# A change to a kernel

A Trainium2 kernel in raw Bass. Each change is traced through the code before it is run; then its result is given, and at the end why.

## The inputs

From the reference program:

~~~python
kernel_name = 'mk_gnn_resnorm_d4_gnn_r16_b4ee9a'
~~~

The reference program's inputs, by name, type and shape:

~~~text
x: float32 [6250, 128]
src: int32 [200000]
dst: int32 [200000]
edge_attr_3: float32 [200000, 3]
edge_weight1: float32 [200000, 1]
L0_gnn_t_emb: float32 [128]
L0_gnn_g1: float32 [128]
L0_gnn_bn1: float32 [128]
L0_gnn_W1: float32 [128, 128]
L0_gnn_b1: float32 [128]
L0_gnn_Wt1: float32 [128, 128]
L0_gnn_bt1: float32 [128]
L0_gnn_g2: float32 [128]
L0_gnn_bn2: float32 [128]
L0_gnn_W2: float32 [128, 128]
L0_gnn_b2: float32 [128]
L0_gnn_Wt2: float32 [128, 128]
L0_gnn_bt2: float32 [128]
L1_gnn_W: float32 [128, 128]
L1_gnn_att_src: float32 [4, 32]
L1_gnn_att_dst: float32 [4, 32]
L1_gnn_bias: float32 [128]
L2_gnn_Wq: float32 [128, 128]
L2_gnn_bq: float32 [128]
L2_gnn_Wk: float32 [128, 128]
L2_gnn_bk: float32 [128]
L2_gnn_Wv: float32 [128, 128]
L2_gnn_bv: float32 [128]
L2_gnn_We1: float32 [128, 1]
L2_gnn_be1: float32 [128]
L2_gnn_We2: float32 [8, 128]
L2_gnn_be2: float32 [8]
L2_gnn_Wo: float32 [128, 128]
L2_gnn_bo: float32 [128]
L2_gnn_ln_g: float32 [128]
L2_gnn_ln_b: float32 [128]
L3_gnn_W_msg: float32 [256, 128]
L3_gnn_b_msg: float32 [128]
L3_gnn_W_upd: float32 [256, 128]
L3_gnn_b_upd: float32 [128]
~~~

## The kernel

This version passes the check below. Parts that the changes do not touch are left out, as marked.

~~~python
import itertools
import math
from contextlib import ExitStack
import concourse.bass as bass
from concourse import mybir
F32 = mybir.dt.float32
BF16 = mybir.dt.bfloat16
I32 = mybir.dt.int32
ALU = mybir.AluOpType
ACT = mybir.ActivationFunctionType
AX = mybir.AxisListType
P = 128
# ... lines 13 to 18 left out
NB1 = NB + 1
BC = 7
NCH = NB // BC
EP = P
EC = 1568
LAST = E - (EP - 1) * EC
G = 2
# ... lines 26 to 31 left out
BODY = 16
HALF = BODY // 2
# ... lines 34 to 42 left out
ROUND_COLUMNS = 16
TURNS = EC // ROUND_COLUMNS
QJ = 31
Q = QJ * P
SIDE = 8
SUB = 2 * SIDE
# ... lines 49 to 72 left out
class Link:
    def __init__(self, sem):
        self.sem, self.base, self.n, self.turn, self.per = sem, 0, 0, 0, 0
    def loop(self, turn, per):
        self.base += self.n
        self.turn, self.per, self.n = turn, per, 0
    def end(self, turns):
        assert self.n == self.per, (self.n, self.per)
        self.base += turns * self.per
        self.turn, self.per, self.n = 0, 0, 0
    def __call__(self, eng, ins):
        ins.then_inc(self.sem, 1)
        self.n += 1
        eng.wait_ge(self.sem, self.turn * self.per + self.base + self.n)
class Bufs:
    pass
def allocate(nc, ctx, a, out):
# ... lines 90 to 100 left out
    k.sem = phase_sem
# ... lines 102 to 115 left out
    k.ramp = sb("ramp", [P, P])
    k.row = sb("row", [P, 1])
    k.ident = sb("ident", [P, P])
# ... lines 119 to 122 left out
    k.ident_bf = sb("ident_bf", [P, P], BF16)
# ... lines 124 to 145 left out
    room = sb("room", [P, sum(sizes)])
# ... lines 147 to 151 left out
    k.chunk_room = room
# ... lines 153 to 156 left out
    k.psum = [k.psum_pair[i // 2][:, i % 2 * 512:(i % 2 + 1) * 512] for i in range(8)]
# ... lines 158 to 168 left out
    k.dhi, k.mask, k.cell_key = (k.big[0:EP, i * EC:(i + 1) * EC] for i in range(4, 7))
    k.dhi_bf = k.big[0:EP, 7 * EC:7 * EC + EC // 2].bitcast(BF16)
    k.dlo_bf = k.big[0:EP, 7 * EC + EC // 2:8 * EC].bitcast(BF16)
# ... lines 172 to 174 left out
    k.shi_bf = xx[0:EP, 3 * EC:3 * EC + EC // 2].bitcast(BF16)
# ... lines 176 to 188 left out
    k.cells = k.acc[:, 4096:4096 + SUB * P].rearrange("p (r c) -> p r c", c=P)
# ... lines 190 to 206 left out
def load_phase(nc, k):
# ... lines 208 to 210 left out
    link = Link(k.sem("const_step"))
    pattern = k.h[:, :, :].rearrange("p b c -> p (b c)")
    with nc.Block() as block:
        @block.sync
        def _(sp):
            count = [0]
# ... lines 217 to 243 left out
            sp.wait_ge(loaded, count[0])
# ... lines 245 to 261 left out
        def _(dve):
            half = TD // 2
            dve.memset(k.raw_s[96:EP, :], NP).then_inc(padded, 1)
            dve.memset(k.raw_d[96:EP, :], NP).then_inc(padded, 1)
            dve.memset(k.w_f[96:EP, :], 0.0).then_inc(padded, 1)
# ... lines 267 to 282 left out
            dve.tensor_scalar(k.upto[:, :], k.ramp[:, :], k.row[:, 0:1], None, ALU.is_ge).then_inc(k.const, 1)
def fields_phase(nc, k):
    link = Link(k.sem("field_step"))
    with nc.Block() as block:
        @block.vector
        def _(dve):
# ... lines 289 to 291 left out
            dve.tensor_copy(k.dhi_bf, k.shifted)
            link(dve, dve.tensor_copy(k.dhi, k.shifted))
            link(dve, dve.tensor_scalar(k.shifted, k.raw_d, P - 1, None, ALU.bitwise_and))
            dve.tensor_copy(k.dlo_bf, k.shifted)
            link(dve, dve.tensor_scalar(k.mask, k.dhi, float(NB), PAD, ALU.is_ge, ALU.mult))
            link(dve, dve.tensor_tensor(k.dst_rec[:, :, 1], k.shifted, k.mask, ALU.add))
            dve.tensor_scalar(k.src_rec[:, :, 0], k.raw_d, float(NP - 1), None, ALU.min)
            dve.tensor_scalar(k.dst_rec[:, :, 0], k.raw_s, float(NP - 1), None, ALU.min)
            link(dve, dve.tensor_scalar(k.shifted, k.raw_s, 7, None, ALU.arith_shift_right))
            link(dve, dve.tensor_copy(k.shi_bf, k.shifted))
            link(dve, dve.tensor_scalar(k.shifted, k.raw_s, P - 1, None, ALU.bitwise_and))
            link(dve, dve.tensor_scalar(k.mask, k.shi_bf, float(NB), PAD, ALU.is_ge, ALU.mult))
            dve.tensor_tensor(k.src_rec[:, :, 1], k.shifted, k.mask, ALU.add)
            dve.tensor_scalar(k.shi64_bf, k.shi_bf, 64.0, None, ALU.mult)
# ... lines 306 to 330 stand in the diff
    count, base = k.cell_count[0:NB1, :], k.cell_base[0:NB1, :]
    with nc.Block() as block:
        @block.vector
        def _(dve):
            dve.memset(none, 0.0).then_inc(zeroed, 1)
            dve.memset(k.zeros[:, 0:P], 0.0)
            def body(i, first_turn):
                for r in range(2):
# ... lines 339 to 351 stand in the diff
            link(dve, dve.tensor_scalar(col_i, total, float(GE - 1), None, ALU.add))
            link(dve, dve.tensor_scalar(col_i, col_i, GSH, None, ALU.arith_shift_right))
            dve.tensor_copy(col, col_i).then_inc(rounded, 1)
            link(dve, dve.tensor_tensor_scan(base, count, k.zeros[0:NB1, 0:NB1], 0.0, ALU.add, ALU.add))
            link(dve, dve.tensor_tensor(base, base, count, ALU.subtract))
            dve.wait_ge(ended, 1)
            link(dve, dve.tensor_scalar(first, prefix[0:NB1, 0:1], float(GE), None, ALU.mult))
            link(dve, dve.tensor_copy(end, prefix[0:NB, 1:2]))
            dve.tensor_scalar(base, base, first, None, ALU.add)
            dve.tensor_scalar(past, k.loc[0:NB, 0:NG], end, None, ALU.is_ge).then_inc(compared, 1)
            dve.wait_ge(tabled, 1)
            table = k.block_of["src"]
            dve.memset(table[0:1, NG:NG + 1], 0)
            dve.tensor_scalar(table[0:1, 0:512], k.psum[4][0:1, 0:512], float(NB - 1), None, ALU.min)
            dve.tensor_scalar(table[0:1, 512:NG], k.psum[5][0:1, 0:NG - 512], float(NB - 1), None, ALU.min)
# ... lines 367 to 387 stand in the diff
            pe.wait_ge(compared, 1)
            pe.matmul(k.psum[4][0:1, 0:512], k.ones[0:NB, 0:1], past[:, 0:512], start=True, stop=True)
            pe.matmul(k.psum[5][0:1, 0:NG - 512], k.ones[0:NB, 0:1], past[:, 512:NG], start=True, stop=True)\
                .then_inc(tabled, 1)
class Stream:
    def __init__(self, k):
        self.k = k
        self.made, self.turned, self.turn_copied, self.spread, self.ranked, self.added, self.table_copied, \
            self.looked, self.picked, self.slotted = (k.sem("stream_" + n) for n in (
                "made", "turned", "turn_copied", "spread", "ranked", "added", "table_copied", "looked", "picked",
                "slotted"))
# ... lines 399 to 407 stand in the diff
        room = room[:, 256:]
        self.matches = [room[:, m * P:(m + 1) * P] for m in range(4)]
        self.chosen = [room[:, 512 + m * 64:512 + m * 64 + NB1] for m in range(4)]
        room = room[:, 768:]
        take = lambda m: room[:, m * 16:(m + 1) * 16]
        self.rank, self.pick, self.shift_f, self.low_f = (take(m) for m in range(4))
        self.place, self.shift_i, self.low_i = (take(m).bitcast(I32) for m in range(4, 7))
# ... lines 415 to 428 stand in the diff
                    dve.wait_ge(self.picked, i * ROUND_COLUMNS + g * 4)
                for u in range(4):
                    m = g * 4 + u
                    dve.scalar_tensor_tensor(
# ... lines 433 to 468 stand in the diff
                pe.wait_ge(self.ranked, i * ROUND_COLUMNS + g * 4 - 4)
            for u in range(4):
                t = bass.ds(i * ROUND_COLUMNS + g * 4 + u, 1)
                keys = self.key_bank[g % 2][:, u * P:(u + 1) * P]
# ... lines 473 to 489 stand in the diff
                        if not first or g >= 2:
                            pe.wait_ge(self.picked, i * ROUND_COLUMNS + g * 4 - 4)
# ... lines 492 to 500 stand in the diff
            act.wait_ge(self.turned, i * 4 + g + 1)
# ... lines 502 to 519 stand in the diff
        self.spanned, self.placed, self.split, self.chosen, self.used, self.addressed, self.numbered = (
            k.sem("incidence_" + n) for n in ("spanned", "placed", "split", "chosen", "used", "addressed", "numbered"))
        self.link = Link(k.sem("incidence_step"))
        self.loads = [(b * 2, min(2, QJ - b * 2)) for b in range(-(-QJ // 2))]
        self.of_row = k.acc[0:NB, 0:Q]
        acc = k.acc[:, Q:]
        self.table = acc[0:NB, 0:5 * NB]
        acc = acc[:, 256:]
        self.past = acc[0:NB, 0:QC]
        acc = acc[:, 512:]
        self.work = [acc[0:NB, m * 64:m * 64 + NB] for m in range(6)]
        acc = acc[:, 384:]
# ... lines 532 to 539 left out
        self.number, self.valid, self.last, self.value, self.first, self.apart = (
            acc[:, m * 32:m * 32 + QJ] for m in range(6))
# ... lines 542 to 547 left out
    def vector(self, dve):
        k, link = self.k, self.link
        base, count = k.cell_base[0:NB, 0:NB], k.cell_count[0:NB, 0:NB]
        ends_i, ends, spans, upto, whole, shifts = self.work
        ends_i, shifts = ends_i.bitcast(I32), shifts.bitcast(I32)
        table = self.table.rearrange("p (f d) -> p f d", d=NB)
# ... lines 554 to 590 left out
        dve.sem_inc(self.split, 1)
        for b, (j, n) in enumerate(self.loads):
# ... lines 593 to 602 left out
            dve.sem_inc(self.used, 1)
# ... lines 604 to 628 left out
    def tensor(self, pe):
# ... lines 630 to 634 left out
        for b, (j, n) in enumerate(self.loads):
            if b >= 8:
                pe.wait_ge(self.used, b - 7)
# ... lines 638 to 647 left out
    def sync(self, sp):
# ... lines 649 to 651 left out
        with self.nc.allow_non_contiguous_dma(reason="one integer per incidence"):
            sp.dma_start(k.addr_dram.rearrange("j p -> p j"), k.inc_addr[:, :]).then_inc(stored, 16)
        sp.wait_ge(stored, 16)
class Rank:
    def __init__(self, k, key):
        self.k, self.key = k, key
        self.counted, self.summed, self.rounded, self.ended, self.compared, self.tabled, self.tabled_read, \
            self.picked, self.merged = (k.sem(f"{key}_{s}") for s in (
                "counted", "summed", "rounded", "ended", "compared", "tabled", "tabled_read", "picked", "merged"))
        self.link = Link(k.sem(key + "_step"))
        self.spans = [(lo, min(lo + 512, EC)) for lo in range(0, EC, 512)]
        self.cnt = k.tmp[:, 0:NB1]
        self.col_i, self.col = k.st[0:NB, 0, 0:1].bitcast(I32), k.st[0:NB, 0, 1:2]
        self.group = k.loc[0:NB, 0:NG]
# ... lines 666 to 672 stand in the diff
            .then_inc(self.summed, 1)
        pe.wait_ge(self.rounded, 1)
        pe.matmul(ps[3][0:NB, 0:1], k.upto[0:NB, 0:NB], self.col, start=True, stop=True).then_inc(self.ended, 1)
        pe.wait_ge(self.compared, 1)
        pe.matmul(ps[4][0:1, 0:512], k.ones[0:NB, 0:1], self.past[:, 0:512], start=True, stop=True)
        pe.matmul(ps[5][0:1, 0:NG - 512], k.ones[0:NB, 0:1], self.past[:, 512:NG], start=True, stop=True)\
            .then_inc(self.tabled, 1)
        pe.wait_ge(self.tabled_read, 1)
        def add(rows, start, stop):
            for m, (lo, up) in enumerate(self.spans):
                last = pe.matmul(ps[m][0:EP, 0:up - lo], k.ident[0:EP, 0:EP], rows[:, lo:up], start=start,
                                 stop=stop, skip_group_check=True)
            last.then_inc(self.merged, 1)
        add(k.zeros, True, False)
        with pe.Fori(0, NB1) as b:
# ... lines 688 to 693 stand in the diff
        tot_i, tot = k.tmp[:, 64:64 + NB1].bitcast(I32), k.tmp[:, 128:128 + NB1]
# ... lines 695 to 706 stand in the diff
        link(dve, dve.tensor_copy(tot, tot_i))
        link(dve, dve.tensor_tensor_scan(pre[0:EP, :], tot[0:EP, :], k.zeros[:, 0:NB1], 0.0, ALU.add, ALU.add))
        link(dve, dve.tensor_tensor(pre[0:EP, :], pre[0:EP, :], tot[0:EP, :], ALU.subtract))
        link(dve, dve.scalar_tensor_tensor(k.offs[0:EP, :], pre[0:EP, :], float(GE), ps[1][0:EP, 0:NB1],
                                           ALU.mult, ALU.add))
        link(dve, dve.tensor_scalar(self.col_i, ps[2][0:NB, 0:1], float(GE - 1), None, ALU.add))
        link(dve, dve.tensor_scalar(self.col_i, self.col_i, GSH, None, ALU.arith_shift_right))
        dve.tensor_copy(self.col, self.col_i).then_inc(self.rounded, 1)
        dve.wait_ge(self.ended, 1)
        link(dve, dve.tensor_copy(end, ps[3][0:NB, 0:1]))
        dve.tensor_scalar(self.past, self.group, end, None, ALU.is_ge).then_inc(self.compared, 1)
        dve.wait_ge(self.tabled, 1)
        table = k.block_of[self.key]
        dve.memset(table[0:1, NG:NG + 1], 0)
        dve.tensor_scalar(table[0:1, 0:512], ps[4][0:1, 0:512], float(NB - 1), None, ALU.min)
        dve.tensor_scalar(table[0:1, 512:NG], ps[5][0:1, 0:NG - 512], float(NB - 1), None, ALU.min)\
            .then_inc(self.tabled_read, 1)
        with dve.Fori(0, NB1) as b:
            link.loop(b, 2)
            link(dve, dve.tensor_scalar(k.mask, hi, k.ramp[0:EP, bass.ds(b, 1)], None, ALU.is_equal))
            link(dve, dve.tensor_tensor_scan(k.scan, k.mask, k.zeros, k.offs[0:EP, bass.ds(b, 1)],
                                             ALU.add, ALU.add))
            dve.wait_ge(self.merged, b + 1)
            dve.tensor_tensor(k.posf, k.scan, k.mask, ALU.mult).then_inc(self.picked, 1)
# ... lines 731 to 742 left out
class Scatter:
    SETS = 3
# ... lines 745 to 750 left out
    def gpsimd(self, pool, slotted=None, extra=None):
        for t in range(EC):
            if slotted and t % ROUND_COLUMNS == 0:
                pool.wait_ge(slotted, t // ROUND_COLUMNS + 1)
            if extra and t == 4 * ROUND_COLUMNS:
                extra(pool)
            turn, r = divmod(t // HALF, self.SETS)
            if t % HALF == 0 and turn:
                pool.wait_ge(self.scattered[r], turn * HALF * 16)
# ... lines 760 to 764 left out
def rank_phase(nc, k):
    turned = k.sem("we2_turned")
    scatter, stream, incidence, rank = Scatter(k, "src"), Stream(k), Incidence(nc, k), Rank(k, "dst")
    with nc.Block() as block:
        @block.gpsimd
        def _(pool):
            incidence.gpsimd(pool)
            scatter.gpsimd(pool, slotted=stream.slotted)
        @block.sync
        def _(sp):
            incidence.sync(sp)
        @block.scalar
        def _(act):
            stream.scalar(act)
        @block.tensor
        def _(pe):
            pe.transpose(k.psum[7][:, 0:H2], k.we2[:, :], k.ident[0:H2, 0:H2]).then_inc(turned, 1)
# ... lines 782 to 793 stand in the diff
def second_scatter_phase(nc, k):
    scatter = Scatter(k, "dst")
    loaded, turned, copied, rowed, halved, sined, taken = (k.sem("cut_" + s) for s in (
        "loaded", "turned", "copied", "rowed", "halved", "sined", "taken"))
    fetched = [k.sem("bias_fetched0"), k.sem("bias_fetched1")]
    hidden, mixed, added = (k.sem("bias_" + n) for n in ("hidden", "mixed", "added"))
    gathered, brought, mapped, kept, addressed, made, grown, joined = (k.sem("cell_" + n) for n in (
        "gathered", "brought", "mapped", "kept", "addressed", "made", "grown", "joined"))
    celled = [k.sem("cell_up"), k.sem("cell_down")]
    stored = [[k.sem(f"cell_stored{c}{b}") for b in range(2)] for c in range(2)]
    seam_stored = k.sem("cell_seam_stored")
    link = Link(k.sem("cut_step"))
# ... lines 806 to 811 left out
    mix = (k.psum[4], k.psum[5])
    cell_bank = ((k.psum[0], k.psum[1]), (k.psum[6], k.psum[7]))
    rows = [k.chunk_room[:, m * 3 * P:(m + 1) * 3 * P] for m in range(4)]
    rounds = [(j, min(4, QJ - j)) for j in range(0, QJ, 4)]
    both = T // (2 * SIDE)
# ... lines 817 to 821 left out
        for m, place in enumerate(places):
# ... lines 823 to 825 left out
    with nc.Block() as block:
# ... lines 827 to 836 left out
        def _(sp):
# ... lines 838 to 843 left out
            sp.wait_ge(taken, 1)
# ... lines 845 to 876 left out
        def _(pe):
            pe.wait_ge(loaded, 16)
            for m in range(T // P):
# ... lines 880 to 883 left out
                last.then_inc(turned, 1)
            pe.wait_ge(copied, T // P)
            for b, (j, n) in enumerate(rounds):
                if b >= 2:
                    pe.wait_ge(kept, 3 * (b - 1))
                flag, to, frm = (k.psum[b % 2 + 2 * m] for m in range(3))
# ... lines 890 to 919 left out
            def mix_step(j, n, first):
                pe.wait_ge(hidden, j * (2 * U) + n + 1)
                if not first or n >= 2:
                    pe.wait_ge(added, j * (2 * U) + n - 1)
# ... lines 924 to 927 left out
            def body(j, first, units):
                for s in range(2):
                    pe.wait_ge(made, j * 2 + s + 1)
                    for b in range(2):
                        grow(j, s, b, first)
                        if units:
                            mix_step(j, s * U + b, first)
# ... lines 935 to 941 left out
        def _(act):
            act.wait_ge(halved, 1)
            act.activation(w, w, ACT.Sin).then_inc(sined, 1)
            act.wait_ge(taken, 1)
            for b, (j, n) in enumerate(rounds):
                for m, out in enumerate((k.cell_flag, k.cell_dst, k.cell_src)):
                    act.wait_ge(mapped, 3 * b + m + 1)
                    width = (n + 1 if m == 0 and j + n == QJ else n) * P
# ... lines 950 to 958 left out
            def keep_bias(j, n):
                act.wait_ge(mixed, j * (2 * U) + n + 1)
                act.activation(k.big[:, bass.ds((j * (2 * U) + n) * (W * H2), W * H2)], mix[n % 2][:, 0:W * H2],
                               ACT.Copy).then_inc(added, 1)
            def body(j, first, units, kept_units):
                for s in range(2):
                    if units:
                        for b in range(U):
                            silu(j, s * U + b, first)
                    before = (j, 0) if s else (j - 1, 1)
                    if first and not s:
                        continue
                    if kept_units[s]:
                        for b in range(U):
                            keep_bias(before[0], before[1] * U + b)
                    store(act, 1, *before)
# ... lines 975 to 983 left out
        def _(dve):
            dve.wait_ge(loaded, 16)
            for m in range(T // P):
                dve.wait_ge(turned, m + 1)
                if m >= 4:
                    dve.wait_ge(rowed, 32 * (m - 3))
                dve.tensor_copy(rows[m % 4], k.psum[m % 2][:, 0:3 * P]).then_inc(copied, 1)
# ... lines 991 to 1003 left out
            dve.sem_inc(taken, 1)
            def hots(j, s, first):
                at = bass.ds(j * (2 * SUB) + s * SUB, SUB)
# ... lines 1007 to 1009 left out
                one_hots(dve, k, k.cell_hot[s][1], k.cell_dst[:, at], P).then_inc(made, 1)
# ... lines 1011 to 1037 left out
            dve.scalar_tensor_tensor(k.cell_seam, k.cells[:, SIDE - 1, :], k.cell_flag[:, Q + P - 1:Q + P],
                                     k.cells[:, SUB - 1, :], ALU.mult, ALU.add).then_inc(joined, 1)
            dve.wait_ge(added, T // W)
# ... lines 1041 to 1043 left out
def prepare_phase(nc, k):
    turned, copied, summed, spread, plus_one, rooted = (k.sem("prep_" + n) for n in (
        "turned", "copied", "summed", "spread", "plus_one", "rooted"))
    link = Link(k.sem("prep_step"))
    turn = ("L2_gnn_Wq", "L2_gnn_Wk", "L2_gnn_Wv", "L2_gnn_Wo")
    temb_rep = k.wk[:, 0:C]
    x_clear, x_loaded, spilled = k.sem("x_clear"), k.sem("x_loaded"), k.sem("bias_spilled")
    with nc.Block() as block:
# ... lines 1052 to 1061 left out
        def _(pe):
            for m, n in enumerate(turn):
                last = pe.transpose(k.psum[0][:, m * C:(m + 1) * C], k.w[n][:, :], k.ident[:, :])
            last.then_inc(turned, 1)
            pe.wait_ge(spread, 1)
            pe.matmul(k.psum[2][:, 0:C], temb_rep, k.w["L0_gnn_Wt1"][:, :], start=True, stop=True)
            pe.matmul(k.psum[2][:, C:2 * C], temb_rep, k.w["L0_gnn_Wt2"][:, :], start=True, stop=True)\
                .then_inc(summed, 1)
# ... lines 1070 to 1074 left out
        def _(dve):
            dve.memset(k.x[:, NB - 1, :], 0.0).then_inc(x_clear, 1)
            dve.tensor_scalar(k.dinv[:, :], k.deg[:, :], 1.0, None, ALU.add).then_inc(plus_one, 1)
            dve.tensor_scalar(temb_rep, k.ones[:, :], k.temb[:, 0:1], None, ALU.mult).then_inc(spread, 1)
            dve.wait_ge(turned, 1)
# ... lines 1080 to 1083 left out
            dve.wait_ge(summed, 1)
# ... lines 1085 to 1107 left out
def pass_phase(nc, k, name, which, table, row, kind):
    n = name + "_"
    hot, turned, copied, looked, scored, weighed, ready, ready_too, matched, reduced, added = (
        k.sem(n + s) for s in ("hot", "turned", "copied", "looked", "scored", "weighed", "ready",
                               "ready_too", "matched", "reduced", "added"))
    summed, leaned, lowered, multiplied, scaled, finished = (
        k.sem(n + s) for s in ("summed", "leaned", "lowered", "multiplied", "scaled", "finished"))
    link = Link(k.sem(n + "step"))
# ... lines 1116 to 1124 left out
    width = {"sum": C, "gat": A1, "value": A2, "max": 0, "logit": 0}[kind]
# ... lines 1126 to 1149 left out
    def wait(eng, sem, count):
        if not (isinstance(count, int) and count <= 0):
            eng.wait_ge(sem, count)
# ... lines 1153 to 1160 left out
    used = {"logit": scored}.get(kind, matched)
    with nc.Block() as block:
# ... lines 1163 to 1190 left out
        def _(pool):
# ... lines 1192 to 1202 left out
            for first in range(0, T, QUARTER):
                if first >= BODY:
                    pool.wait_ge(used, (first - BODY + QUARTER) // G)
                    if keeps:
                        pool.wait_ge(kept[first % BODY // QUARTER], first // BODY * 16)
                    pool.sem_inc(k.passed, 1)
# ... lines 1209 to 1213 left out
        def _(act):
            def turn_hot(g, i, j):
                act.wait_ge(turned, g + 1)
# ... lines 1217 to 1241 left out
        def _(pe):
            def turn(g, i, j):
                pe.wait_ge(hot, g + 1)
                wait(pe, copied, g - 1)
                for t in range(G):
                    last = pe.transpose(tb[j % 2][:, t * P:(t + 1) * P], k.oneh[:, ring(j) + t, :],
                                        k.ident[:, :])
                last.then_inc(turned, 1)
# ... lines 1250 to 1258 left out
            def multiply(g, i, j):
# ... lines 1260 to 1262 left out
                else:
                    wait(pe, added, g + 1 - SUM_RING)
# ... lines 1265 to 1283 left out
        def _(dve):
# ... lines 1285 to 1289 left out
            def add(g, i, j):
                b = dve.value_load(blocks[0:1, bass.ds(g, 1)], min_val=0, max_val=NB - 1)
                dve.wait_ge(matched, g + 1)
                wait(dve, added, g)
                mine = k.acc[:, bass.ds(b * width, width)]
                dve.tensor_tensor(mine, mine, agg[j % SUM_RING][:, 0:width], ALU.add).then_inc(added, 1)
# ... lines 1296 to 1300 left out
            def reduce_peaks(g, i, j):
                dve.wait_ge(matched, g + 1)
                wait(dve, added, g - 1)
                view = k.psum_pair[j % MAX_RING].rearrange("p (t h c) -> p h t c", t=G, h=H1)
                dve.tensor_reduce(peaks[:, j % 2, :], view, AX.XY, ALU.max).then_inc(reduced, 1)
            def take_peaks(g, i, j):
                b = dve.value_load(blocks[0:1, bass.ds(g, 1)], min_val=0, max_val=NB - 1)
                dve.wait_ge(reduced, g + 1)
                wait(dve, added, g)
                mine = k.maxa[:, bass.ds(b * H1, H1)]
                dve.tensor_tensor(mine, mine, peaks[:, j % 2, :], ALU.max).then_inc(added, 1)
            def endpoint_values(j):
                return vb[j % 2][:, 0:G * looks].rearrange("p (t c) -> p t c", t=G)
            def sum_scores(g, i, j):
# ... lines 1315 to 1317 left out
                dve.tensor_tensor(sums, k.gat[:, ring(j):ring(j) + G, C:A1], endpoint_values(j)[:, :, 0:H1],
                                  ALU.add).then_inc(summed, 1)
            def lean_scores(g, i, j):
                dve.wait_ge(summed, g + 1)
# ... lines 1322 to 1352 left out
            def cut_logits(g, i, j):
                dve.wait_ge(scaled, g + 1)
                for t in range(G):
                    at = i * BODY + G * j + t
# ... lines 1357 to 1371 left out
def gather_phase(nc, k, name, rows, strips, total):
# ... lines 1373 to 1375 left out
    summed, drained_a, drained_v, turned, out_a, out_v = (k.sem(n + s) for s in (
        "summed", "drained_a", "drained_v", "turned", "out_a", "out_v"))
    cells = k.cells_dram.rearrange("(s p d) c -> s p (d c)", p=P, d=NB)
# ... lines 1379 to 1383 left out
    with nc.Block() as block:
        @block.sync
        def _(sp):
            for m, (half, src) in enumerate(steps):
                if m >= ring:
                    sp.wait_ge(summed, (m - ring + 1) * BANKS)
# ... lines 1390 to 1392 left out
        def _(pe):
            for m, (half, src) in enumerate(steps):
                pe.wait_ge(loaded[m % ring], 16 * (m // ring + 1))
                for b in range(BANKS):
# ... lines 1397 to 1401 left out
                    pe.matmul(k.psum[b][:, 0:WID], rows[:, src, :], strips[m % ring][:, b * WID:(b + 1) * WID],
                              start=(src == 0), stop=(src == NB - 1)).then_inc(summed, 1)
            pe.wait_ge(drained_a, 2 * len(mine_a))
            pe.wait_ge(drained_v, 2 * len(mine_v))
            for g, (b, width) in enumerate(quads):
# ... lines 1407 to 1411 left out
                last.then_inc(turned, 1)
        @block.scalar
        def _(act):
            for half in range(2):
                for b in mine_a:
                    act.wait_ge(summed, (half * NB + NB - 1) * BANKS + b + 1)
                    to, frm = drain(half, b)
                    act.activation(to, frm, ACT.Copy).then_inc(drained_a, 1)
            for g, (b, width) in enumerate(quads):
                if g % 2 == 0:
                    act.wait_ge(turned, g + 1)
# ... lines 1423 to 1425 left out
        def _(dve):
            for half in range(2):
                for b in mine_v:
                    dve.wait_ge(summed, (half * NB + NB - 1) * BANKS + b + 1)
                    to, frm = drain(half, b)
                    dve.tensor_copy(to, frm).then_inc(drained_v, 1)
            for g, (b, width) in enumerate(quads):
                if g % 2:
                    dve.wait_ge(turned, g + 1)
                    dve.tensor_copy(total[:, b * P:(b + width) * P], k.psum[g % 8][:, 0:width * P]).then_inc(out_v, 1)
class Chunk:
    def __init__(self, nc, k, name):
        self.nc, self.k, self.name = nc, k, name
        self.link = Link(k.sem(name + "_step"))
# ... lines 1440 to 1442 left out
        self.room = k.sem(name + "_room")
# ... lines 1444 to 1449 left out
    def norm(self, dve, i, n, per, src, dst):
        k, link, st = self.k, self.link, self.k.st
# ... lines 1452 to 1454 left out
        dve.sem_inc(k.passed, 1)
# ... lines 1456 to 1473 left out
def dense_phase(nc, k, name, before, after, mats, jobs, stores=()):
    c = Chunk(nc, k, name)
    link = c.link
    with nc.Block() as block:
# ... lines 1478 to 1487 left out
        def _(act):
            with act.Fori(0, NCH) as i:
                for n, job in enumerate(jobs):
                    if job == "turn":
                        act.wait_ge(c.turned, i + 1)
# ... lines 1493 to 1496 left out
                    else:
                        m = len([q for q in jobs[:n + 1] if q != "turn"])
                        act.wait_ge(c.asked, i * len([q for q in jobs if q != "turn"]) + m)
                        job(c, act).then_inc(c.given, 1)
        if mats:
            @block.tensor
            def _(pe):
                with pe.Fori(0, NCH) as i:
# ... lines 1505 to 1509 left out
                    last.then_inc(c.turned, 1)
# ... lines 1511 to 1517 left out
        if stores:
            @block.sync
            def _(sp):
                sp.sem_inc(c.room, 1)
                with sp.Fori(0, NCH) as i:
# ... lines 1523 to 1527 left out
                    sp.sem_inc(c.room, 1)
# ... lines 1529 to 1536 left out
        link = c.link
# ... lines 1538 to 1540 left out
    before.links = 5
# ... lines 1542 to 1544 left out
        link = c.link
        inv = k.dinv[:, bass.ds(i * BC, BC)].unsqueeze(2).to_broadcast([P, BC, C])
        link(dve, dve.tensor_tensor(by_blocks(k.h, i), product(k, 0), inv, ALU.mult))
    after.links = 1
    return after
def gcn_sum(k, c, dve, i, bias):
    link = c.link
# ... lines 1552 to 1559 left out
        link = c.link
# ... lines 1561 to 1564 left out
    before.links = 7
# ... lines 1566 to 1568 left out
        link = c.link
# ... lines 1570 to 1575 left out
    before.links = 8
    def after(c, dve, i):
        link = c.link
# ... lines 1579 to 1584 left out
    after.links = 5
    return before, after
def extreme_phase(nc, k, name, src, width, use):
    turned, diagonal, spread, ready = (k.sem(f"{name}_{s}") for s in ("turned", "diagonal", "spread", "ready"))
    link = Link(k.sem(name + "_step"))
# ... lines 1590 to 1592 left out
    with nc.Block() as block:
        @block.vector
        def _(dve):
            src(dve, link, part)
            dve.sem_inc(ready, 1)
            dve.wait_ge(turned, 1)
            link(dve, dve.tensor_reduce(top, k.psum[0][0:width, 0:P], AX.X, ALU.max))
            dve.tensor_scalar(diag, k.ident[0:width, 0:width], top, None, ALU.mult).then_inc(diagonal, 1)
            dve.wait_ge(spread, 1)
# ... lines 1602 to 1604 left out
        def _(pe):
            pe.wait_ge(ready, 1)
            pe.transpose(k.psum[0][0:width, 0:P], part, k.ident[:, :]).then_inc(turned, 1)
            pe.wait_ge(diagonal, 1)
            pe.matmul(k.psum[1][:, 0:width], k.ones[0:width, :], diag, start=True, stop=True)\
                .then_inc(spread, 1)
def shift_phase(nc, k):
    stored, to_store, room = k.sem("shift_stored"), k.sem("shift_to_store"), k.sem("shift_room")
# ... lines 1613 to 1636 left out
    link = Link(k.sem("self_step"))
# ... lines 1638 to 1655 left out
def stage_gat_out(k):
# ... lines 1657 to 1659 left out
        link = c.link
# ... lines 1661 to 1677 left out
    before.links = 11
    def after(c, dve, i):
        link = c.link
        link(dve, dve.tensor_tensor(by_blocks(k.h, i), product(k, 0), c.bc(k.v["L2_gnn_bq"][:, :]), ALU.add))
        dve.wait_ge(c.room, i + 1)
        link(dve, dve.tensor_tensor(c.o, product(k, 1), c.bc(k.v["L2_gnn_bk"][:, :]), ALU.add))
        dve.tensor_tensor(c.s, product(k, 2), c.bc(k.v["L2_gnn_bv"][:, :]), ALU.add).then_inc(c.to_store, 1)
        dve.wait_ge(c.room, i + 2)
    after.links = 2
# ... lines 1687 to 1701 left out
def stage_attention_out(k):
    def before(c, dve, i):
        link = c.link
# ... lines 1705 to 1708 left out
        dve.tensor_tensor(by_heads(c.y, H2), by_heads(acc[:, :, 0:C], H2),
                          den.unsqueeze(3).to_broadcast([P, BC, H2, D2]), ALU.mult).then_inc(c.rows_ready, 1)
    before.links = 2
    def after(c, dve, i):
        link = c.link
# ... lines 1714 to 1721 left out
    after.links = 13
# ... lines 1723 to 1726 left out
    before.links = 0
    def after(c, dve, i):
        link = c.link
# ... lines 1730 to 1735 left out
    after.links = 4
# ... lines 1737 to 1741 left out
    before.links = 0
    def after(c, dve, i):
        c.link(dve, dve.tensor_tensor(by_blocks(k.h, i), by_blocks(k.h, i), product(k, 0), ALU.add))
    after.links = 1
# ... lines 1746 to 1749 left out
    before.links = 0
    def after(c, dve, i):
        link = c.link
# ... lines 1753 to 1755 left out
    after.links = 5
# ... lines 1757 to 1790 left out
        before, after, tanh_job = stage_gat_out(k)
# ... lines 1792 to 1819 left out
~~~

## The check

Each version is built for the chip and then run in the instruction-level simulator with its race detector on. The run must end, and the outputs must be finite and agree with the reference within bounds. A version can fail by a data race, a semaphore race, a deadlock, NaN or inf, wrong values, a read of memory that it has not written, or a refusal by the build. The simulator fills memory that was never written with NaN and refuses most reads of bytes that still belong to an earlier tile.

## Change 1, to the kernel above

~~~diff
--- before.py
+++ after.py
@@ -306,25 +306,28 @@
             dve.scalar_tensor_tensor(k.cell_key, k.shi_bf, 64.0, k.dhi, ALU.mult, ALU.add)
 def pairs(row):
     return row.rearrange("p (o i) -> p o i", i=2)
-def one_hots(dve, k, out, row, width):
+def one_hots(dve, k, out, row, width, first=0):
     ramp = k.ramp_pair[:, 0:width, :].unsqueeze(1).to_broadcast([P, 8, width, 2])
-    return dve.tensor_tensor(out[:, :, 0:width, :], ramp, pairs(row).unsqueeze(2).to_broadcast([P, 8, width, 2]),
+    return dve.tensor_tensor(out[:, :, first:first + width, :], ramp, pairs(row).unsqueeze(2).to_broadcast([P, 8, width, 2]),
                              ALU.is_equal)
 def column(hot, m, width):
     return hot[:, m // 2, 0:width, m % 2]
+BOTH = NB1 + P
 def count_phase(nc, k):
-    made, taken, zeroed, summed, rounded, ended, compared, tabled = (k.sem("count_" + n) for n in (
-        "made", "taken", "zeroed", "summed", "rounded", "ended", "compared", "tabled"))
+    made, taken, zeroed, summed, drained, turned, rounded, ended, compared, tabled = (k.sem("count_" + n) for n in (
+        "made", "taken", "zeroed", "summed", "drained", "turned", "rounded", "ended", "compared", "tabled"))
     link = Link(k.sem("count_step"))
     hots, at = [], 0
     for r in range(2):
         hots.append([])
-        for width in (NB1, NB1, P):
+        for width in (NB1, BOTH):
             hots[r].append(k.chunk_room[:, at:at + width * 8].bitcast(BF16)
                            .rearrange("p (o c i) -> p o c i", o=8, i=2))
             at += width * 8
-    none = k.chunk_room[:, at:at + P // 2].bitcast(BF16)
-    cells, degrees, prefix = k.psum[0][0:NB1, 0:NB1], k.psum[1][:, 0:NB1], k.psum[2]
+    none = k.chunk_room[:, at:at + P].bitcast(BF16)
+    counts = k.psum[0][0:NB1, 0:BOTH]
+    by_to = k.chunk_room[0:NB1, at + P:at + P + BOTH]
+    cells, degrees, prefix = k.psum[1][0:NB1, 0:NB1], k.psum[1][:, 64:64 + NB1], k.psum[2]
     col_i, col, first = k.st[0:NB1, 0, 0:1].bitcast(I32), k.st[0:NB1, 0, 1:2], k.st[0:NB1, 0, 2:3]
     end, total = k.st[0:NB, 0, 3:4], k.st[0:NB1, 0, 4:5]
     past = k.cut[0:NB, 0:NG]
@@ -339,13 +342,15 @@
                     at = bass.ds((i * 2 + r) * ROUND_COLUMNS, ROUND_COLUMNS)
                     if not first_turn:
                         dve.wait_ge(taken, i * 2 + r - 1)
-                    one_hots(dve, k, hots[r][0], k.shi_bf[:, at], NB1)
-                    one_hots(dve, k, hots[r][1], k.dhi_bf[:, at], NB1)
-                    one_hots(dve, k, hots[r][2], k.dlo_bf[:, at], P).then_inc(made, 1)
+                    one_hots(dve, k, hots[r][0], k.dhi_bf[:, at], NB1)
+                    one_hots(dve, k, hots[r][1], k.shi_bf[:, at], NB1)
+                    one_hots(dve, k, hots[r][1], k.dlo_bf[:, at], P, NB1).then_inc(made, 1)
             body(0, True)
             with dve.Fori(1, TURNS // 2) as i:
                 body(i, False)
             dve.wait_ge(summed, 1)
+            dve.tensor_copy(by_to, counts).then_inc(drained, 1)
+            dve.wait_ge(turned, 1)
             dve.tensor_copy(k.deg[:, :], degrees[:, 0:NB])
             link(dve, dve.tensor_copy(count, cells))
             link(dve, dve.tensor_reduce(total, count, AX.X, ALU.add))
@@ -367,21 +372,19 @@
         @block.tensor
         def _(pe):
             pe.wait_ge(zeroed, 1)
-            pe.matmul(cells, none[:, 0:NB1], none[:, 0:NB1], start=True, stop=False, skip_group_check=True)
-            pe.matmul(degrees, none, none[:, 0:NB1], start=True, stop=False, skip_group_check=True)
+            pe.matmul(counts, none[:, 0:NB1], none[:, 0:BOTH], start=True, stop=False, skip_group_check=True)
             with pe.Fori(0, TURNS // 2) as i:
                 for r in range(2):
                     pe.wait_ge(made, i * 2 + r + 1)
                     for m in range(ROUND_COLUMNS):
-                        to = column(hots[r][1], m, NB1)
-                        pe.matmul(cells, column(hots[r][0], m, NB1), to, start=False, stop=False,
-                                  skip_group_check=True)
-                        last = pe.matmul(degrees, column(hots[r][2], m, P), to, start=False, stop=False,
-                                         skip_group_check=True)
+                        last = pe.matmul(counts, column(hots[r][0], m, NB1), column(hots[r][1], m, BOTH),
+                                         start=False, stop=False, skip_group_check=True)
                     last.then_inc(taken, 1)
-            pe.matmul(cells, none[:, 0:NB1], none[:, 0:NB1], start=False, stop=True, skip_group_check=True)
-            pe.matmul(degrees, none, none[:, 0:NB1], start=False, stop=True, skip_group_check=True)\
+            pe.matmul(counts, none[:, 0:NB1], none[:, 0:BOTH], start=False, stop=True, skip_group_check=True)\
                 .then_inc(summed, 1)
+            pe.wait_ge(drained, 1)
+            pe.transpose(cells, by_to[:, 0:NB1], k.ident[0:NB1, 0:NB1])
+            pe.transpose(degrees, by_to[:, NB1:BOTH], k.ident[0:NB1, 0:NB1]).then_inc(turned, 1)
             pe.wait_ge(rounded, 1)
             pe.matmul(prefix[0:NB1, 0:1], k.below[0:NB1, 0:NB1], col, start=True, stop=True)
             pe.matmul(prefix[0:NB1, 1:2], k.upto[0:NB1, 0:NB1], col, start=True, stop=True).then_inc(ended, 1)
@@ -399,9 +402,10 @@
         self.link = Link(k.sem("stream_step"))
         size = NB1 * 8
         room = k.chunk_room
-        self.hot_s, self.hot_d = (room[:, m * size:(m + 1) * size].bitcast(BF16)
-                                  .rearrange("p (o c i) -> p o c i", o=8, i=2) for m in range(2))
-        room = room[:, 2 * size:]
+        hots = [room[:, m * size:(m + 1) * size].bitcast(BF16).rearrange("p (o c i) -> p o c i", o=8, i=2)
+                for m in range(4)]
+        self.hot_s, self.hot_d = hots[0:2], hots[2:4]
+        room = room[:, 4 * size:]
         self.turn_sb = [room[0:NB1, m * 512:(m + 1) * 512] for m in range(2)]
         room = room[:, 1024:]
         self.tables = [room[0:NB1, m * 64:m * 64 + NB1] for m in range(4)]
@@ -415,14 +419,13 @@
         ps = k.psum
         self.table = ps[0][0:NB1, 0:NB1]
         self.turn_bank, self.key_bank, self.look_bank = ps[1:3], ps[3:5], ps[5:7]
-    def vector(self, dve):
+    def vector(self, dve, rank):
         k, link = self.k, self.link
-        def body(i, first):
+        def make_hots(i, r):
             at = bass.ds(i * ROUND_COLUMNS, ROUND_COLUMNS)
-            dve.wait_ge(self.added, i * ROUND_COLUMNS + 1)
-            one_hots(dve, k, self.hot_s, k.shi_bf[:, at], NB1)
-            one_hots(dve, k, self.hot_d, k.dhi_bf[:, at], NB1).then_inc(self.made, 1)
-            dve.wait_ge(self.made, i + 1)
+            one_hots(dve, k, self.hot_s[r], k.shi_bf[:, at], NB1)
+            one_hots(dve, k, self.hot_d[r], k.dhi_bf[:, at], NB1).then_inc(self.made, 1)
+        def body(i, r, first, last, count=None):
             for g in range(4):
                 dve.wait_ge(self.spread, i * 4 + g + 1)
                 if not first or g:
@@ -433,36 +436,52 @@
                         self.matches[u], self.key_bank[g % 2][:, u * P:(u + 1) * P],
                         k.cell_key[:, bass.ds(i * ROUND_COLUMNS + m, 1)], k.lower[:, :], ALU.is_equal, ALU.mult,
                         accum_out=self.rank[:, m:m + 1]).then_inc(self.ranked, 1)
+                if g == 0 and not last:
+                    dve.wait_ge(self.added, i * ROUND_COLUMNS + 1)
+                    make_hots(i + 1, 1 - r)
+                if g and count:
+                    count(g)
                 dve.wait_ge(self.looked, i * ROUND_COLUMNS + g * 4 + 4)
                 for u in range(4):
                     m = g * 4 + u
                     dve.scalar_tensor_tensor(
                         self.chosen[u], self.look_bank[g % 2][:, u * 64:u * 64 + NB1], 1.0,
-                        column(self.hot_d, m, NB1), ALU.mult, ALU.mult,
+                        column(self.hot_d[r], m, NB1), ALU.mult, ALU.mult,
                         accum_out=self.pick[:, m:m + 1]).then_inc(self.picked, 1)
             dve.wait_ge(self.picked, i * ROUND_COLUMNS + ROUND_COLUMNS)
             link(dve, dve.tensor_tensor(self.place, self.rank, self.pick, ALU.add))
+            dve.tensor_scalar(self.low_i, self.place, P - 1, None, ALU.bitwise_and)
             link(dve, dve.tensor_scalar(self.shift_i, self.place, 7, None, ALU.arith_shift_right))
-            link(dve, dve.tensor_scalar(self.low_i, self.place, P - 1, None, ALU.bitwise_and))
+            dve.tensor_copy(self.low_f, self.low_i)
             link(dve, dve.tensor_copy(self.shift_f, self.shift_i))
-            link(dve, dve.tensor_copy(self.low_f, self.low_i))
+            at = bass.ds(i * ROUND_COLUMNS, ROUND_COLUMNS)
             dve.scalar_tensor_tensor(k.pos["src"][:, at], self.low_f, float(TD), self.shift_f,
                                      ALU.mult, ALU.add).then_inc(self.slotted, 1)
-        body(0, True)
-        with dve.Fori(1, TURNS) as i:
-            link.loop(i - 1, 5)
-            body(i, False)
-        link.end(TURNS - 1)
+        make_hots(0, 0)
+        body(0, 0, True, False)
+        body(1, 1, False, False)
+        with dve.Fori(1, 1 + NB1 // 2) as i:
+            link.loop(i - 1, 6)
+            body(i * 2, 0, False, False, lambda g: g == 2 and rank.count(dve, i * 2 - 2))
+            body(i * 2 + 1, 1, False, False, lambda g: g == 2 and rank.count(dve, i * 2 - 1))
+        link.end(NB1 // 2)
+        with dve.Fori(1 + NB1 // 2, TURNS // 2 - 1) as i:
+            link.loop(i - (1 + NB1 // 2), 6)
+            body(i * 2, 0, False, False)
+            body(i * 2 + 1, 1, False, False)
+        link.end(TURNS // 2 - 2 - NB1 // 2)
+        body(TURNS - 2, 0, False, False)
+        body(TURNS - 1, 1, False, True)
     def tensor(self, pe):
         k = self.k
         pe.matmul(self.table, k.ident[0:NB1, 0:NB1], k.cell_base[0:NB1, :], start=True, stop=False,
                   skip_group_check=True).then_inc(self.added, 1)
-        def turn(i, g, first):
+        def turn(i, r, g, first):
             if not first or g >= 2:
                 pe.wait_ge(self.turn_copied, i * 4 + g - 1)
             for u in range(4):
                 last = pe.matmul(self.turn_bank[g % 2][0:NB1, u * P:(u + 1) * P],
-                                 column(self.hot_s, g * 4 + u, NB1), k.ident_bf[:, :], start=True, stop=True)
+                                 column(self.hot_s[r], g * 4 + u, NB1), k.ident_bf[:, :], start=True, stop=True)
             last.then_inc(self.turned, 1)
         def spread(i, g, first):
             if not first or g >= 2:
@@ -473,17 +492,18 @@
                 pe.matmul(keys, k.shi64_bf[:, t].to_broadcast([P, P]), k.ident_bf[:, :], start=True, stop=False)
                 last = pe.matmul(keys, k.dhi_bf[:, t].to_broadcast([P, P]), k.ident_bf[:, :], start=False, stop=True)
             last.then_inc(self.spread, 1)
-        def body(i, first):
-            pe.wait_ge(self.made, i + 1)
-            turn(i, 0, first)
-            spread(i, 0, first)
+        def body(i, r, first, last):
             for g in range(4):
                 if g < 3:
-                    turn(i, g + 1, first)
+                    turn(i, r, g + 1, first)
                     spread(i, g + 1, first)
+                elif not last:
+                    pe.wait_ge(self.made, i + 2)
+                    turn(i + 1, 1 - r, 0, False)
+                    spread(i + 1, 0, False)
                 for m in range(g * 4, g * 4 + 4):
                     pe.wait_ge(self.table_copied, i * ROUND_COLUMNS + m + 1)
-                    pe.matmul(self.table, column(self.hot_s, m, NB1), column(self.hot_d, m, NB1), start=False,
+                    pe.matmul(self.table, column(self.hot_s[r], m, NB1), column(self.hot_d[r], m, NB1), start=False,
                               stop=False, skip_group_check=True).then_inc(self.added, 1)
                     if m % 4 == 0:
                         pe.wait_ge(self.turn_copied, i * 4 + g + 1)
@@ -492,9 +512,16 @@
                     pe.matmul(self.look_bank[g % 2][:, m % 4 * 64:m % 4 * 64 + NB1],
                               self.turn_sb[g % 2][:, m % 4 * P:(m % 4 + 1) * P], self.tables[m % 4],
                               start=True, stop=True).then_inc(self.looked, 1)
-        body(0, True)
-        with pe.Fori(1, TURNS) as i:
-            body(i, False)
+        pe.wait_ge(self.made, 1)
+        turn(0, 0, 0, True)
+        spread(0, 0, True)
+        body(0, 0, True, False)
+        body(1, 1, False, False)
+        with pe.Fori(1, TURNS // 2 - 1) as i:
+            body(i * 2, 0, False, False)
+            body(i * 2 + 1, 1, False, False)
+        body(TURNS - 2, 0, False, False)
+        body(TURNS - 1, 1, False, True)
     def scalar(self, act):
         k = self.k
         def copy_turn(i, g, first):
@@ -502,18 +529,21 @@
             if not first or g >= 2:
                 act.wait_ge(self.looked, i * ROUND_COLUMNS + g * 4 - 4)
             act.activation(self.turn_sb[g % 2], self.turn_bank[g % 2][0:NB1, :], ACT.Copy).then_inc(self.turn_copied, 1)
-        def body(i, first):
-            copy_turn(i, 0, first)
+        def body(i, first, last):
             for m in range(ROUND_COLUMNS):
                 if m % 4 == 0 and m < 12:
                     copy_turn(i, m // 4 + 1, first)
+                elif m == 12 and not last:
+                    copy_turn(i + 1, 0, False)
                 act.wait_ge(self.added, i * ROUND_COLUMNS + m + 1)
                 if not first or m >= 4:
                     act.wait_ge(self.looked, i * ROUND_COLUMNS + m - 3)
                 act.activation(self.tables[m % 4], self.table, ACT.Copy).then_inc(self.table_copied, 1)
-        body(0, True)
-        with act.Fori(1, TURNS) as i:
-            body(i, False)
+        copy_turn(0, 0, True)
+        body(0, True, False)
+        with act.Fori(1, TURNS - 1) as i:
+            body(i, False, False)
+        body(TURNS - 1, False, True)
 class Incidence:
     def __init__(self, nc, k):
         self.nc, self.k = nc, k
@@ -666,7 +696,7 @@
         self.past = k.cut[0:NB, 0:NG]
     def tensor(self, pe):
         k, ps, cnt = self.k, self.k.psum, self.cnt
-        pe.wait_ge(self.counted, 1)
+        pe.wait_ge(self.counted, NB1)
         pe.matmul(ps[0][:, 0:NB1], k.ones[0:EP, :], cnt[0:EP, :], start=True, stop=True)
         pe.matmul(ps[1][0:EP, 0:NB1], k.below[0:EP, 0:EP], cnt[0:EP, :], start=True, stop=True)
         pe.matmul(ps[2][0:NB, 0:1], cnt[0:EP, 0:NB], k.ones[0:EP, 0:1], start=True, stop=True)\
@@ -688,6 +718,11 @@
             pe.wait_ge(self.picked, b + 1)
             add(k.posf, False, False)
         add(k.zeros, False, True)
+    def count(self, dve, b):
+        k = self.k
+        dve.wait_ge(self.counted, b)
+        dve.tensor_scalar(k.mask, k.dhi, k.ramp[0:EP, bass.ds(b, 1)], 0.0, ALU.is_equal, ALU.add,
+                          accum_out=self.cnt[0:EP, bass.ds(b, 1)]).then_inc(self.counted, 1)
     def vector(self, dve):
         k, ps, link, cnt = self.k, self.k.psum, self.link, self.cnt
         hi = k.dhi
@@ -695,12 +730,6 @@
         pre = k.tmp[:, 192:192 + NB1]
         end = k.st[0:NB, 0, 2:3]
         link(dve, dve.memset(k.zeros, 0.0))
-        with dve.Fori(0, NB1) as b:
-            link.loop(b, 1)
-            link(dve, dve.tensor_scalar(k.mask, hi, k.ramp[0:EP, bass.ds(b, 1)], 0.0, ALU.is_equal,
-                                        ALU.add, accum_out=cnt[0:EP, bass.ds(b, 1)]))
-        link.end(NB1)
-        dve.sem_inc(self.counted, 1)
         dve.wait_ge(self.summed, 1)
         link(dve, dve.tensor_scalar(tot_i, ps[0][:, 0:NB1], float(GE - 1), None, ALU.add))
         link(dve, dve.tensor_scalar(tot_i, tot_i, GSH, None, ALU.arith_shift_right))
@@ -782,12 +811,13 @@
             stream.tensor(pe)
             pe.wait_ge(stream.slotted, TURNS)
             incidence.tensor(pe)
+            pe.wait_ge(incidence.used, len(incidence.loads))
             rank.tensor(pe)
         @block.vector
         def _(dve):
             dve.wait_ge(turned, 1)
             dve.tensor_copy(k.we2t[:, :], k.psum[7][:, 0:H2])
-            stream.vector(dve)
+            stream.vector(dve, rank)
             incidence.vector(dve)
             dve.wait_ge(incidence.addressed, 1)
             rank.vector(dve)
~~~

### Trace

1. The diff in its order.
   - `one_hots`: gains `first`, an offset into the output's third dimension.
   - `count_phase`: hots are two per slot (NB1 and BOTH wide). `none` doubles and `by_to` is new. `counts` sits in psum[0]; `cells` moves to psum[1], beside `degrees`. Semaphores `drained` and `turned` are new, with a DVE copy and two PE transposes.
   - `Stream`: two hot_s and two hot_d buffers, with made/turn/spread for round i+1 issued inside round i. Links per body change.
   - `Rank.count`: moved into the stream rounds; `counted` now reaches NB1.
   - `rank_phase`: PE waits `incidence.used` before `rank.tensor`.

2. Constants. The value of NB is left out. It is a multiple of 7, and `self.table = acc[0:NB, 0:5 * NB]` must fit before `acc[:, 256:]`, so NB ≤ 51. NB=49 fits, giving NB1=50 (even) and BOTH=178. TURNS = 1568/16 = 98.

3. Count layout. Old hots took (50+50+128)*8 = 1824 floats per slot; the new take 50*8+178*8 = 1824. Two slots end at 3648, `none` at 3776 (256 bf16, of which 178 are used), and `by_to` at 3954. The old end was 3712. The room's size line is left out, so growth of 242 columns cannot be checked against it. The regions are mutually disjoint.

4. Does the second half of hots[r][1] have a writer? shi fills columns 0:50 and dlo fills 50:178 through `first=NB1`. `made` rides on the dlo write, last on the DVE FIFO. Reuse: at i=1, r=0 the wait is `taken` ≥ 1, the PE's finished turn 0 of slot 0. At the last, i=48, r=1, it is 96, which is turn 95 in slot 1. Closed.

5. Values. `counts` = dhi hotᵀ × [shi | dlo], so rows are dst-high. Transposing [50,50] gives [src, dst], the old `cells`. Transposing [50,128] gives [128,50], the old `degrees` ([dlo, dhi]). Both use the 50×50 fp32 identity, the shape that the contraction over 50 partitions needs. The output is 178 fp32, inside one 2 KiB bank. The zero matmul with `start=True` covers all 50×178, and every later one adds. Integer counts are exact in fp32.

6. Bank order. DVE copies psum[0] after `summed`; PE waits `drained` before reading `by_to`; DVE reads psum[1] after `turned`, attached to the second transpose. PE matmuls complete in program order, so one increment covers both. The second transpose clears written bits, not data, as the Trainium skill's PSUM page says, so `cells` survives. No collision.

7. Stream hot buffers. In round i DVE waits `added` ≥ 16i+1, then overwrites hots 1-r. Their last PE readers are turns and table matmuls of round i-1, whose table increments end at 1+16i. Round 0: 1, the seed. Round 1: 17. Round 96: 1537. DVE's own `chosen` reads of round i-1 ended at `picked` ≥ 16i. Closed.

8. The line `dve.wait_ge(self.made, i + 1)` is gone; is DVE's read of hot_d unordered after its own write? The Vector page warns that queue order alone leaves a same-engine read stale. Here `chosen` follows `looked` ≥ 16i+4g+4, and that PE matmul sits behind PE's `made` ≥ i+1. The write has completed by then. Closed.

9. PE prefetch at g=3 of round 0: `made` ≥ 2 was raised in DVE's g=0. turn(1,1,0) waits turn_copied ≥ 3, the copy of (0,2), last user of turn bank 0. spread(1,0) waits ranked ≥ 12, last user of key bank 0. ACT's (0,2) copy needs turned 3 and looked 4; ranks 9..12 need spread 3 and looked 8. All are issued before PE's g=3. No cycle.

10. ACT at m=12 waits turned ≥ 5 and looked ≥ 12, then copies into turn_sb[0], last read by looks 9..12. PE issues turned 5 before needing table_copied 13, so ACT is released first. PE's round 0 m=12 needs turn_copied 4, made at ACT m=8. Round 1 m=0 needs turn_copied 5, the prefetched copy. In round 97 PE, ACT and DVE all skip the prefetch. Turns total 98*4 on both sides.

11. Loop coverage. DVE: 0, 1, then i=1..25 (2..51), i=26..47 (52..95), 96, 97. PE: 0, 1, 2..95, 96, 97. ACT: 0, 1..96, 97. Equal.

12. Links. Each body has place, shift_i and shift_f: 3, and two bodies give 6. Bodies 0 and 1 leave n=6, then `loop` folds that in. Ends are 25 and 22 (49-2-25); both match. Unlinked low_i precedes the linked shift_i on the strict FIFO Vector queue, so the link's wait covers it. low_f before shift_f is alike. The assertion holds.

13. Rank.count. b runs i*2-2 and i*2-1 for i=1..25: 0..49, one per body at g==2. The first wait is ≥ 0, the last ≥ 49; `counted` ends at 50 = NB1. Mask rewrites are separated by these waits. `dhi` is not written in the printed stream. The accum form is the old instruction with the same operands.

14. Does `cnt` in k.tmp[:, 0:50] survive the stream and incidence? The printed stream uses chunk_room and the printed incidence uses acc. Lines 532 to 539 and 554 to 628 are left out; no printed line writes tmp there.

15. PE may now reach rank.tensor early, since `counted` is 50 by round 51. Banks 0..2 could still be read by incidence. The new wait `used` ≥ 16 (QJ=31, 16 loads) matches the 16 `sem_inc(self.used, 1)` calls. The zeros operand is read only after tabled_read, later than the linked memset. Any PSUM read after the load loop is in unprinted lines.

16. Weighing. Slot reuse, prefetch order, link totals and transposed values all close. The riskiest new access is rank.tensor's early write to psum[0..2], closed by the wait on `incidence.used`. What remains is the unprinted room size and unprinted users of tmp. The forecast is that the version passes.

Verdict before the run: it passes the check (chance of passing: 80 in 100).

### Result

The version passed the check. It also gave the right result on a Trainium2 chip.

## Why change 1 passed

A near version failed with a data race:

~~~text
PsumBankConflict: PSUM bank conflict (core 0): DVE READ(banks0) and the earlier PE WRITE(banks0) both use PSUM bank 0, partitions 0-31, and nothing orders them: the earlier instruction is PE instruction #9451 and engine DVE is only synchronized with PE instructions through #9437.
Prior Instruction I-6876 :  PE Matmult wait:S[dst_counted_41]>=50 out=[dt.float32@banks0_set:[[1024, 128], [1, 50]]] in=[dt.float32@tmp_set:[[256, 128], [1, 50]], dt.float32@ones_set:[[128, 128], [1, 128]]] start_tensor_calc=True stop_tensor_calc=True tile_size=(128, 128) tile_position=(0, 0) 
[cut]
~~~

From that version to this one:

~~~diff
--- before.py
+++ after.py
@@ -812,4 +812,5 @@
             pe.wait_ge(stream.slotted, TURNS)
             incidence.tensor(pe)
+            pe.wait_ge(incidence.used, len(incidence.loads))
             rank.tensor(pe)
         @block.vector
~~~

The easiest place to break was PE's entry into `rank.tensor`. In the old code, `rank.vector` raised `counted` only after `incidence.vector`, through its counting loop and `dve.sem_inc(self.counted, 1)`. That wait also kept PE off PSUM until the DVE had finished with incidence.

The change moves the counts into stream rounds 2 to 51. `pe.wait_ge(self.counted, NB1)` can therefore be met before incidence starts. Inside `incidence.tensor`, `pe.wait_ge(self.used, b - 7)` reaches only 8 at the last load, b = 15, so it leaves up to eight later loads unconfirmed.

The near version lacked only `pe.wait_ge(incidence.used, len(incidence.loads))`. Its message names a PE Matmult waiting for `dst_counted` >= 50, with `tmp` and `ones` as inputs and 50 output columns. That is the first `rank.tensor` matmul, into `ps[0]`. It conflicts with a DVE read of bank 0 that is likely an incidence read, since the message does not name the DVE instruction.

The added wait asks for 16, one per load (QJ = 31, two per load), before that write. The rule comes from the message, that nothing orders the two uses of a bank, and the Trainium skill's PSUM page says likewise that engines must be kept apart by bank and quadrant.

The trace in hindsight. The forecast was right. Step 15 decided it: counts finish by round 51, so the new `used` ≥ 16 wait must replace the order lost with the old loop. It did not work out that incidence's own last wait is only 8.



Steps 3, 14 and 15 rested on left-out lines: the room size, users of `tmp`, and PSUM reads around `dve.sem_inc(self.used, 1)`. The build settles the room doubt, and the right results, in the simulator and on the chip, speak for `cnt` surviving. The simulator run reported no unordered PSUM read after the load loop. Whether each DVE read has completed before its `sem_inc` cannot be shown from the printed lines.

To carry over. When a producer's work is hoisted ahead of another phase, list what else its semaphore wait was ordering. Here, check that the consumer's first PSUM write still waits for the last reads of the phase in between, whose own ring wait stops short of the final loads.
